# A change to a kernel

A Trainium2 kernel in Tile for eight cores. Each change is traced through the code before it is run; then its result is given, and at the end why.

## The inputs

From the reference program:

~~~python
kernel_name = 'mk_seq_preln_d2_jaxref_r8_4f5690'
~~~

The reference program's inputs, by name, type and shape, before any split over the cores:

~~~text
L0_attn_x: bfloat16 [4, 512, 256]
L0_attn_Wq: bfloat16 [256, 256]
L0_attn_bq: bfloat16 [256]
L0_attn_Wk: bfloat16 [256, 256]
L0_attn_bk: bfloat16 [256]
L0_attn_Wv: bfloat16 [256, 256]
L0_attn_bv: bfloat16 [256]
L0_attn_Wo: bfloat16 [256, 256]
L0_attn_bo: bfloat16 [256]
L0_ffn_router_w: bfloat16 [256, 64]
L0_ffn_router_bias: bfloat16 [64]
L0_ffn_wg: bfloat16 [64, 256, 64]
L0_ffn_wu: bfloat16 [64, 256, 64]
L0_ffn_wd: bfloat16 [64, 64, 256]
L0_ffn_swg: bfloat16 [2, 256, 256]
L0_ffn_swu: bfloat16 [2, 256, 256]
L0_ffn_swd: bfloat16 [2, 256, 256]
L1_attn_gamma: bfloat16 [256]
L1_attn_beta: bfloat16 [256]
L1_attn_W1: bfloat16 [128, 256]
L1_attn_b1: bfloat16 [128]
L1_attn_W2: bfloat16 [64, 128]
L1_attn_b2: bfloat16 [64]
L1_attn_W3: bfloat16 [1, 64]
L1_attn_b3: bfloat16 [1]
L1_attn_Wqkv: bfloat16 [192, 256]
L1_attn_bqkv: bfloat16 [192]
L1_attn_Wout: bfloat16 [256, 64]
L1_attn_bout: bfloat16 [256]
L1_ffn_weight: bfloat16 [256, 256]
L1_ffn_scale_weight: bfloat16 [256]
L1_ffn_bias: bfloat16 [256]
~~~

## The kernel

This version passes the check below. Parts that the changes do not touch are left out, as marked.

~~~python
import contextlib
import concourse.bass as bass
from concourse import mybir
BF = mybir.dt.bfloat16
F16 = mybir.dt.float16
F32 = mybir.dt.float32
I32 = mybir.dt.int32
ACT = mybir.ActivationFunctionType
OP = mybir.AluOpType
AX = mybir.AxisListType
GROUP = [list(range(8))]
NEG = -1.0e30
def input_shard_spec():
    return {"L0_attn_x": (("core_a", "core_b"), None, None)}
def kernel(tc, ins, outs):
# ... lines 16 to 20 left out
    def mm(o, pairs, **kw):
        n = len(pairs)
        for i, (l, r) in enumerate(pairs):
            nc.tensor.matmul(o, l, r, start=(i == 0), stop=(i == n - 1), **kw)
    with tc.sbuf_pool(name="c", bufs=1) as C, tc.sbuf_pool(name="w", bufs=2) as W:
        mes = contextlib.ExitStack()
        M = mes.enter_context(tc.sbuf_pool(name="m", bufs=1))
# ... lines 28 to 43 left out
        def ld_gu(c, eng, which=(0, 1)):
            e = slice(16 * c, 16 * c + 16)
            for wt, n in [((G, "L0_ffn_wg"), (U, "L0_ffn_wu"))[w] for w in which]:
                stg = M.tile([128, 16, 2, 64], BF, name="stg", bufs=6)
# ... lines 48 to 53 left out
        rows = C.tile([1, 4, 256], BF, name="rows")
        bvc = C.tile([128, 2], BF, name="bvc")
        ld(nc.sync, bvc[:], ins["L0_attn_bv"][:].rearrange("(p k) -> p k", k=2))
        ld(nc.sync, rows[:, 1, :], row("L0_attn_bo"))
# ... lines 58 to 74 left out
        w1n = C.tile([128, 256], BF, name="w1n")
        ld(nc.sync, w1n[:], ins["L1_attn_W1"][:, :])
# ... lines 77 to 87 left out
        ld(nc.sync, rows[:, 2, :], row("L1_attn_bout"))
        ld(nc.sync, rows[:, 3, :], row("L1_ffn_bias"))
# ... lines 90 to 107 left out
        kip = tc.keep_in_program_order
        def relayout(a, b):
            for wt, e, stg in big[a:b]:
                kip(nc.gpsimd.tensor_copy(wt[:, :, e, :], stg[:].rearrange("p e k f -> p k e f")))
        ones_w = C.tile([128, 512], BF, name="ones_w")
        nc.vector.memset(ones_w[:], 1.0)
        ones = ones_w[0:1, :]
        id32 = C.tile([128, 128], F32, name="id32")
        nc.gpsimd.memset(id32[:], 1.0)
        nc.gpsimd.affine_select(out=id32[:], in_=id32[:], pattern=[[-1, 128]], compare_op=OP.is_equal, fill=0.0, base=0, channel_multiplier=1)
# ... lines 118 to 120 left out
        nc.scalar.activation(dume[:], ones_w[:, 0:1], ACT.Exp)
        onec = C.tile([128, 1], F16, name="onec")
# ... lines 123 to 125 left out
        phalf = C.tile([128, 4], F32, name="phalf")
        nc.gpsimd.memset(phalf[:], -0.5)
        id16 = C.tile([128, 128], F16, name="id16")
        nc.vector.tensor_copy(id16[:], id32[:])
        idb = C.tile([128, 128], BF, name="idb")
        nc.vector.tensor_copy(idb[:], id32[:])
        idn = C.tile([128, 128], BF, name="idn")
        nc.vector.tensor_scalar(idn[:], id32[:], NEG, None, op0=OP.mult)
        notI = C.tile([128, 640], F32, name="notI")
        def ln_stats(src, n, name):
            st = W.tile([128, n, 6], F32, name=f"st_{name}")
            mv = W.tile([128, n, 2], F32, name=f"mv_{name}")
            rs = W.tile([128, n], F32, name=f"rs_{name}")
            for t in range(n):
                nc.vector.bn_stats(out=st[:, t, :], in_=src(t))
            for t in range(n):
                nc.vector.bn_aggr(out=mv[:, t, :], in_=st[:, t, :])
            nc.vector.tensor_scalar(rs[:], mv[:, :, 1], 1e-5, None, op0=OP.add)
            kip(nc.gpsimd.tensor_tensor(rs[:], rs[:], phalf[:, :n], op=OP.pow))
            return mv, rs
        def ln_apply(o, src, mv, rs, t):
            nc.vector.tensor_scalar(o, src, mv[:, t, 0:1], rs[:, t:t + 1], op0=OP.subtract, op1=OP.mult)
        x1 = C.tile([128, 2, 256], F32, name="x1")
        xThi = C.tile([128, 2, 256], F16, name="xThi")
        xTlo = C.tile([128, 2, 256], BF, name="xTlo")
        combT = C.tile([32, 2, 2, 128], F32, name="combT")
        k4 = C.tile([128, 8, 512], F16, name="k4")
        q4 = C.tile([128, 8, 256], F16, name="q4")
# ... lines 154 to 160 stand in the diff
        w2T = C.tile([128, 64], BF, name="w2T")
        wqkT = C.tile([128, 2, 128], F16, name="wqkT")
# ... lines 163 to 169 stand in the diff
        w3big = C.tile([128, 64], F16, name="w3big")
        wfs = C.tile([128, 2, 256], F16, name="wfs")
        gb32 = C.tile([128, 2], F32, name="gb32")
        swt32 = C.tile([128, 2], F32, name="swt32")
        pas, aes, pbs = contextlib.ExitStack(), contextlib.ExitStack(), contextlib.ExitStack()
        PS = pas.enter_context(tc.psum_pool(name="pa", bufs=4, reuse_waits="tile"))
        A = aes.enter_context(tc.sbuf_pool(name="a", bufs=1, reuse_waits="tile"))
        PBB = pbs.enter_context(tc.psum_pool(name="pab", bufs=2, reuse_waits="tile"))
        E_ = mybir.EngineType
        def pst(name, shape=(128, 512), dt=F32):
            return PS.tile(list(shape), dt, name=name, tag="s")
        pwz = pst("pwz")
        xn = A.tile([128, 4, 256], F32, name="xn")
        aThi = A.tile([128, 2, 512], F16, name="aThi")
        aTlo = A.tile([128, 2, 512], BF, name="aTlo")
        qT = A.tile([128, 2, 256], F32, name="qT")
        kT = A.tile([128, 2, 512], F32, name="kT")
        vhi = A.tile([128, 4, 256], F16, name="vhi")
        vlo = A.tile([128, 4, 256], F16, name="vlo")
        nmax = A.tile([128, 2, 4], F32, name="nmax")
        rsum = A.tile([128, 2, 4], F32, name="rsum")
        rinv = A.tile([128, 2, 4], F32, name="rinv")
        f32t = A.tile([128, 2, 256], F32, name="f32t")
        P = [A.tile([128, 4, 512], F16, name=f"P{t}") for t in range(2)]
        PT = [A.tile([128, 4, 4, 128], F16, name=f"PT{t}") for t in range(2)]
        bvb = A.tile([128, 2, 128], BF, name="bvb")
        xb = A.tile([128, 2, 256], F32, name="xb")
        xn2 = A.tile([128, 2, 256], F32, name="xn2")
        rbb = A.tile([128, 64], F32, name="rbb")
        xT0 = C.tile([128, 2, 128], F16, name="xT0")
# ... lines 200 to 203 left out
        def proj_q(m):
            pq = pst("pq")
            mm(pq[:, :256], [(wa["q"][:, k, 128 * m:128 * m + 128], hl[a][:, k, 0:256]) for k, a in order4])
            nc.vector.tensor_scalar(qT[:, m, :], pq[:, :256], bqk[:, 0, m:m + 1], 0.5, op0=OP.add, op1=OP.mult)
        def proj_k(m):
            pk = pst("pk")
            mm(pk[:], [(wa["k"][:, k, 128 * m:128 * m + 128], hl[a][:, k, :]) for k, a in order4])
# ... lines 211 to 221 left out
        def vproj(t):
            pv = pvs[t] = pst("pv")
            mm(pv[:, :256], [(hl[a][:, k, 128 * t:128 * t + 128], wa["v"][:, k, :]) for k, a in order4])
            nc.scalar.copy(vhi[:, t, :], pv[:, :256])
        def vlow(t):
            nc.vector.tensor_tensor(vlo[:, t, :], pvs[t][:, :256], vhi[:, t, :], op=OP.subtract)
        def ptrans(t, m):
            pt = pts[t, m] = pst("pt", (128, 2, 4, 128), F16)
            for g in range(2):
                for j in range(4):
                    nc.tensor.transpose(pt[:, g, j, :], P[t][:, 2 * m + g, 128 * j:128 * j + 128], id16[:])
        def pcopy(t, m):
            nc.vector.tensor_copy(PT[t][:, 2 * m:2 * m + 2], pts[t, m][:])
        def av0(t):
            pf = st_["pf", t] = pst("pf", (128, 4, 64))
            for h in range(4):
                mm(pf[:, h, :], [(PT[t][:, h, j, :], v[:, j, 64 * h:64 * h + 64]) for j in range(4) for v in (vhi, vlo)])
# ... lines 239 to 241 left out
        def feats_a(t):
            nc.vector.reciprocal(rinv[:, t, :], rsum[:, t, :])
            nc.vector.tensor_tensor(f32t[:, t, :].rearrange("p (h d) -> p h d", h=4), st_["pf", t][:], rinv[:, t, :, None].to_broadcast([128, 4, 64]), op=OP.mult)
            pfT = pst("pfT", (128, 2, 128))
            for k in range(2):
                nc.tensor.transpose(pfT[:, k, :], f32t[:, t, k::2], id32[:])
            st_["pfT", t] = pfT
        def feats_b(t):
            pfT = st_["pfT", t]
            fhi = W.tile([128, 2, 128], F16, name="fhi")
            flo = W.tile([128, 2, 128], BF, name="flo")
            nc.scalar.copy(fhi[:], pfT[:])
            nc.vector.tensor_tensor(flo[:], pfT[:], fhi[:], op=OP.subtract)
            st_["f", t] = (fhi, flo)
        def outp(t):
            po = st_["po", t] = pst("po")
            fs = st_["f", t]
            mm(po[:, :256], [(fs[a][:, k, :], wa["o"][:, k, :]) for k, a in order4])
        def resid(t):
            nc.vector.tensor_tensor(x1[:, t, :], st_["po", t][:, :256], xb[:, t, :], op=OP.add)
            st_["ln", t] = ln_stats(lambda _: x1[:, t, :], 1, "b")
        def rnorm(t):
# ... lines 264 to 266 left out
            for k in range(2):
                nc.tensor.transpose(pT2[:, k, :], xn2[:, t, k::2], id32[:])
        def rcopy(t):
            o = slice(128 * t, 128 * t + 128)
            pT2 = st_["pT2", t]
            nc.scalar.copy(xThi[:, :, o], pT2[:])
            nc.vector.tensor_tensor(xTlo[:, :, o], pT2[:], xThi[:, :, o], op=OP.subtract)
        def logits(t):
            pl = pst("pl")
            mm(pl[:, :64], [((xThi, xTlo)[a][:, k, 128 * t:128 * t + 128], rw[:, k, :]) for k, a in order4])
            nm = W.tile([128, 1], F32, name="nm")
            nc.vector.tensor_reduce(nm[:], pl[:, :64], axis=AX.X, op=OP.max, negate=True)
            nc.vector.tensor_tensor(lb[:, t, :], pl[:, :64], rbb[:], op=OP.add)
# ... lines 280 to 291 left out
        def gu_w(S_, E__, un, i, k):
            if un < 2:
                return S_[:, un, k, 128 * i:128 * i + 128]
            ep = 2 * (un - 2) + i
            return E__[:, k, 2 * ep:2 * ep + 2, :].rearrange("p e f -> p (e f)")
        def gu_half(un, pg, pu, cols, rhs):
            for pd, S_, E__ in ((pg, SG, G), (pu, SU, U)):
                for i in range(2):
                    mm(pd[:, i, cols], [(gu_w(S_, E__, un, i, k), rhs[:, k, :]) for k in range(2)])
        def heat(n):
            ph_ = pst("heat")
            for _ in range(n):
                nc.tensor.matmul(ph_[:, 0:256], ones_w[:, 0:128], ones_w[:, 0:256], start=True, stop=True)
# ... lines 305 to 307 left out
        with tc.manual_schedule(engines={E_.PE, E_.Activation, E_.DVE}):
            for _ in range(13):
                nc.tensor.matmul(pwz[:], ones_w[:, 0:128], ones_w[:], start=True, stop=True)
# ... lines 311 to 313 left out
            pTs = [PBB.tile([128, 2, 256], F32, name="pT", tag="b") for _ in range(2)]
            for t in range(4):
                ln_apply(xn[:, t, :], x_sb[:, t, :], *lns[t // 2], t % 2)
                for k in range(2):
                    nc.tensor.transpose(pTs[t // 2][:, k, 128 * (t % 2):128 * (t % 2) + 128], xn[:, t, k::2], id32[:])
            for hf in range(2):
                o = slice(256 * hf, 256 * hf + 256)
                nc.scalar.copy(aThi[:, :, o], pTs[hf][:])
# ... lines 322 to 341 left out
            mm(pbo[:, :256], [(bvb[:, k, :], wa["o"][:, k, :]) for k in range(2)] + [(ones[:, :128], rows[:, 1, :])])
            nc.vector.tensor_tensor(xb[:], x_sb[:, 0:2, :], pbo[:, None, 0:256].to_broadcast([128, 2, 256]), op=OP.add)
# ... lines 344 to 357 left out
            nc.vector.tensor_tensor(x1[:, 0, :], st_["po", 0][:, :256], xb[:, 0, :], op=OP.add)
# ... lines 359 to 361 left out
            st_["ln", 0] = ln_stats(lambda _: x1[:, 0, :], 1, "b")
# ... lines 363 to 365 left out
            nc.tensor.matmul(prb[:, :64], ones[:, :128], rb_row[:], start=True, stop=True)
# ... lines 367 to 371 left out
            nc.scalar.copy(xT0[:], st_["pT2", 0][:])
            nc.vector.tensor_copy(rbb[:], prb[:, :64])
            pbs.close()
            PG = pas.enter_context(tc.psum_pool(name="pgu", bufs=2, reuse_waits="tile"))
            rcopy(0)
            early_gu = []
            for un in range(2):
                pg = PG.tile([128, 2, 256], F32, name="pg")
                pu = PG.tile([128, 2, 256], F32, name="pu")
                gu_half(un, pg, pu, slice(0, 128), xT0)
                early_gu.append((pg, pu))
                if un == 0:
# ... lines 384 to 391 left out
        kip(g.tensor_copy(gb32[:], gb[:, 0, :]))
        kip(g.memset(w3big[:], 0.0))
        kip(g.tensor_copy(w3big[0:64, 30:31], w3c[0:64, :]))
        kip(g.tensor_copy(w3big[64:128, 31:32], w3c[64:128, :]))
        kip(g.memset(wopk[:], 0.0))
        for k in range(2):
            kip(g.tensor_copy(wopk[:, k, :].rearrange("p (r x) -> p r x", r=4)[:, :, 0:24].rearrange("p r (s d) -> p r s d", d=3)[:, :, :, 0:2],
                              won[:, k, :].rearrange("p (r s d) -> p r s d", r=4, d=2)))
        lv = lrep[:].rearrange("p (r x) -> p r x", r=4)
        iv = id32[:].rearrange("p (r x) -> p r x", r=4)
        kip(g.tensor_copy(lv[:, :, 0:24].rearrange("p r (s d) -> p r s d", d=3), iv[:, :, 2:24:3][:, :, :, None].to_broadcast([128, 4, 8, 3])))
        kip(g.tensor_copy(lv[:, :, 24:32], iv[:, :, 2:3].to_broadcast([128, 4, 8])))
        kip(g.tensor_copy(swt32[:], swt[:]))
        kip(nc.gpsimd.memset(k4[:], 1.0))
        kip(nc.gpsimd.memset(q4[:], 0.0))
        kip(nc.gpsimd.memset(v4[:], 0.0))
        kip(nc.gpsimd.memset(v4[:].rearrange("p j (r s) x -> p (j r) (s x)", r=4)[:, :, 2:2 + 35 * 7 + 1:35], 1.0))
        aes.close()
        x2 = C.tile([128, 2, 256], F32, name="x2")
        with tc.sbuf_pool(name="ms", bufs=4, reuse_waits="tile") as MS:
            acc = [pst(f"acc{t}") for t in range(2)]
            cb = MS.tile([128, 32, 256], F32, name="cb", bufs=1)
            n_units = 18
            sus, hhs, anchor = {}, {}, {}
            def gu(un):
                if un < 2:
                    pg, pu = early_gu[un]
                    gu_half(un, pg, pu, slice(128, 256), xThi[:, :, 128:256])
                else:
                    pg = PG.tile([128, 2, 256], F32, name="pg")
                    pu = PG.tile([128, 2, 256], F32, name="pu")
                    gu_half(un, pg, pu, slice(0, 256), xThi)
# ... lines 424 to 426 left out
            def mul(un, pu, sg):
                if un < 2:
                    hh = MS.tile([128, 2, 256], F16, name="hh")
                    nc.vector.tensor_tensor(hh[:], pu[:], sg[:], op=OP.mult)
                    hhs[un] = hh
                else:
                    su = MS.tile([128, 2, 256], F32, name="su")
                    anchor["dve"] = nc.vector.tensor_tensor(su[:], pu[:], sg[:], op=OP.mult).ins
                    sus[un] = su
            def selm(un):
                hh = MS.tile([128, 2, 256], F16, name="hh")
                nc.vector.tensor_tensor(hh[:], cb[:, 2 * (un - 2):2 * (un - 2) + 2, :], sus[un][:], op=OP.mult)
                hhs[un] = hh
            def down(un):
                for i in range(2):
                    dw = SD[:, 2 * un + i, :] if un < 2 else D[:, 2 * (un - 2) + i, :]
                    for t in range(2):
                        anchor["pe"] = nc.tensor.matmul(acc[t][:, :256], hhs[un][:, i, 128 * t:128 * t + 128], dw, start=(un == 0 and i == 0), stop=(un == n_units - 1 and i == 1)).ins
            def prep0():
# ... lines 446 to 450 left out
                for m in range(2):
                    nc.scalar.activation(wfs[:, m, :], wff[:, m, :], ACT.Identity, bias=wfm[:, m:m + 1])
            def prep():
                tp = PS.tile([128, 1024], BF, name="tpw", tag="s")
                for k in range(2):
                    nc.tensor.transpose(tp[:, 128 * k:128 * k + 128], w1n[:, k::2], idb[:])
                nc.tensor.transpose(tp[:, 256:320], w2n[:], idb[:64, :64])
                for k in range(2):
                    nc.vector.tensor_scalar(w1T[:, k, :], tp[:, 128 * k:128 * k + 128], gb32[:, k:k + 1], None, op0=OP.mult)
                nc.scalar.copy(w2T[:], tp[:, 256:320])
                yield
                pwc = PS.tile([128, 512], F32, name="pwc", tag="s")
                mm(pwc[:, 0:128], [(one32[:], w1T[:, k, :]) for k in range(2)])
                yield
                w1m = W.tile([128, 128], F32, name="w1m", bufs=1)
                nc.vector.tensor_scalar(w1m[:], pwc[:, 0:128], 1.0 / 256, None, op0=OP.mult)
                for k in range(2):
                    nc.vector.tensor_tensor(w1T[:, k, :], w1T[:, k, :], w1m[:], op=OP.subtract)
            st = [gu(0), gu(1)]
            for t in range(2):
                cp = cp0 if t == 0 else top4(1)
                pc = PS.tile([128, 2, 128], F32, name="pc", tag="s")
                for i in range(2):
                    nc.tensor.transpose(pc[0:32, i, :], cp[:, i].rearrange("p u e -> p (u e)"), id32[:])
                nc.vector.tensor_copy(combT[:, :, t, :], pc[0:32])
            for u in range(16):
                for e in range(2):
                    q = 2 * u + e
                    nc.sync.dma_start(out=cb[64 * e:64 * e + 64, 2 * u:2 * u + 2, :],
                                      in_=combT[q:q + 1].rearrange("p i t n -> p (i t n)")[:, None, :].to_broadcast([1, 64, 512]))
            for t in range(2):
                mul(t, *st[t])
            cnt = {"sel": 2, "down": 0}
            def moe_step(un, lag):
                pu_sg = gu(un) if un < n_units else None
                while cnt["sel"] <= un - lag and cnt["sel"] < n_units:
                    selm(cnt["sel"])
                    cnt["sel"] += 1
                while cnt["down"] <= un - lag - 1 and cnt["down"] < n_units:
                    down(cnt["down"])
                    cnt["down"] += 1
                if pu_sg:
                    mul(un, *pu_sg)
# ... lines 494 to 500 stand in the diff
                    if un in (8, 9, 10):
                        with tc.issue_after(anchor["act"]):
                            next(side[8], None)
            for t in range(2):
                nc.vector.tensor_tensor(x2[:, t, :], acc[t][:, :256], x1[:, t, :], op=OP.add)
        pas.close()
        mes.close()
        les = contextlib.ExitStack()
        LC = les.enter_context(tc.sbuf_pool(name="lc", bufs=1, reuse_waits="tile"))
        res = LC.tile([128, 2, 256], F32, name="res")
        resT = LC.tile([128, 2, 256], F16, name="resT")
        xi = LC.tile([128, 2, 256], F32, name="xi")
        px = [LC.tile([128, 512], F16, name=f"px{i}") for i in range(2)]
        every_c = LC.tile([128, 8, 256], F16, name="every_c")
        every_x = LC.tile([128, 8, 512], F16, name="every_x")
        call = LC.tile([128, 512], F16, name="call")
        af = LC.tile([128, 256], F32, name="af")
        qk16 = LC.tile([128, 512], F16, name="qk16")
        ysb = LC.tile([128, 2, 256], BF, name="ysb")
        with tc.psum_pool(name="pb", bufs=2, reuse_waits="tile") as PB, tc.psum_pool(name="pbpad", bufs=2, reuse_waits="tile") as PPAD, tc.psum_pool(name="pbw", bufs=2, reuse_waits="tile") as PW, tc.sbuf_pool(name="bs", bufs=1, reuse_waits="tile") as B:
            xl = B.tile([128, 2, 256], F32, name="xl")
            PPAD.tile([128, 512], F32, name="pad")
            st = B.tile([128, 2, 6], F32, name="st_x")
            mv = B.tile([128, 2, 2], F32, name="mv_x")
            r2 = B.tile([128, 2, 2], F32, name="r2")
            pT3 = PB.tile([128, 2, 256], F32, name="pT3", tag="s")
            x2T = B.tile([128, 2, 256], F32, name="x2T")
            kip(nc.scalar.activation(dume[:], phalf[:, 0:1], ACT.Exp))
            for t in range(2):
                for k in range(2):
                    nc.tensor.transpose(pT3[:, k, 128 * t:128 * t + 128], x2[:, t, k::2], id32[:])
                nc.vector.bn_stats(out=st[:, t, :], in_=x2[:, t, :])
                nc.scalar.copy(x2T[:, :, 128 * t:128 * t + 128], pT3[:, :, 128 * t:128 * t + 128])
            for t in range(2):
                nc.vector.bn_aggr(out=mv[:, t, :], in_=st[:, t, :])
            nc.vector.tensor_scalar(r2[:, 0, :], mv[:, :, 1], 1.0 + 1e-5, 1e-10, op0=OP.mult, op1=OP.add)
# ... lines 537 to 542 stand in the diff
                    nc.tensor.matmul(ph[:, 128 * t:128 * t + 128], w1T[:, k, :], x2T[:, k, 128 * t:128 * t + 128], start=(k == 0), stop=(k == 1))
            dg2 = B.tile([128, 2, 128], F32, name="dg2")
            nc.vector.tensor_scalar(dg2[:, 0, :], id32[:], r2[:, 0, 0:1], None, op0=OP.mult)
            nc.scalar.activation(dg2[:, 1, :], id32[:], ACT.Copy, scale=r2[:, 0, 1:2])
            prb2 = PB.tile([128, 512], F32, name="prb2", tag="u")
            for t in range(2):
                hm = nc.tensor.matmul(prb2[:, 128 * t:128 * t + 128], one32[:], dg2[:, t, :], start=True, stop=True).ins
            rb = B.tile([128, 256], F32, name="rb")
            nc.scalar.activation(rb[:], prb2[:, 0:256], ACT.Copy, scale=-1.0)
            h = B.tile([128, 256], F32, name="h")
            nc.vector.tensor_tensor(call[:, 0:256], ph[:, :256], rb[:], op=OP.mult)
            nc.vector.tensor_tensor(h[:], ph[:, :256], rb[:], op=OP.mult)
            nc.scalar.activation(af[:], h[:], ACT.Identity, scale=-1.0, bias=b1[:])
            pT4 = PB.tile([128, 2, 256], F32, name="pT4", tag="s")
            for t in range(2):
                nc.vector.tensor_scalar(xl[:, t, :], x2[:, t, :], mv[:, t, 0:1], r2[:, 0, t:t + 1], op0=OP.subtract, op1=OP.mult)
                for k in range(2):
                    hm = nc.tensor.transpose(pT4[:, k, 128 * t:128 * t + 128], xl[:, t, k::2], id32[:]).ins
            nc.scalar.copy(px[0][:], pT4[:].rearrange("p k n -> p (k n)"))
            with tc.issue_after(hm):
                tp = PW.tile([128, 1024], BF, name="tpw", tag="w")
# ... lines 564 to 573 stand in the diff
                    nc.scalar.activation(wtT[:, k, :], wraw[:, k, :], ACT.Copy, scale=gb32[:, k:k + 1])
                    for i in range(2):
                        nc.gpsimd.tensor_copy(wqkT[:, k, 64 * i:64 * i + 64].rearrange("p (r d s) -> p r d s", r=4, d=2),
                                              wtT[:, k, 64 * i:64 * i + 64].rearrange("p (r s d) -> p r d s", r=4, s=8))
                pbq = PW.tile([128, 512], F32, name="pbq", tag="w")
                mm(pbq[0:1, 0:192], [(gb[:, 1, k:k + 1], wraw[:, k, :]) for k in range(2)] + [(ones[:, 0:1], bqkv[:])])
                nc.vector.tensor_copy(bqe[:], pbq[0:1, 0:192])
                for i in range(2):
                    nc.gpsimd.tensor_copy(bqkr[:, 64 * i:64 * i + 64].rearrange("p (r d s) -> p r d s", r=4, d=2),
                                          bqe[:, 64 * i:64 * i + 64].rearrange("p (r s d) -> p r d s", r=4, s=8))
                kh = wtT[:, :, 64:128].rearrange("p k (h d) -> p k h d", d=2)
                kb = bqe[:, 64:128].rearrange("p (h d) -> p h d", d=2)
                for d in range(2):
                    nc.scalar.copy(wksT[:, :, 32 * d:32 * d + 32], kh[:, :, :, d])
                    nc.scalar.copy(bks[:, 32 * d:32 * d + 32], kb[:, :, d])
# ... lines 589 to 615 stand in the diff
                cc.remote_dma_broadcast_einops(every_x[:], px[0][:], remote_sem=s1, repeat="R p f -> S p R f")
                cc.wait_inc(s0, 16, acquire=[every_c[:]])
                cc.wait_inc(s1, 16, acquire=[every_x[:]])
            nc.vector.tensor_copy(call[:, 256:512], every_c[:, bass.ds(partner, 1), :].rearrange("p o f -> p (o f)"))
        with tc.psum_pool(name="p1", bufs=1, reuse_waits="tile") as P1, tc.sbuf_pool(name="ls", bufs=3, reuse_waits="tile") as LS, tc.sbuf_pool(name="l1", bufs=2, reuse_waits="tile") as L1:
            def at_tile():
                return P1.tile([128, 2, 512], F32, name="pat", tag="at", bufs=3)
            def av_tile(t, shape, dt, name):
                return P1.tile(shape, dt, name=name, tag="sim" if t else "av")
            tok = LC.tile([128, 4, 192], F32, name="tok")
            kmx = LC.tile([128, 2], F32, name="kmx")
            kdg = LC.tile([128, 2, 128], F32, name="kdg")
            mtab = LC.tile([128, 256], F32, name="mtab")
            qpn = LC.tile([128, 2, 2, 2, 32], F32, name="qpn")
            qab = LC.tile([128, 2, 2, 32], F32, name="qab")
            alf = LC.tile([128, 2, 8, 32], F32, name="alf")
            obd = LC.tile([128, 3, 64], F32, name="obd")
            def put_ps(ts, src):
                pm = kvs["pm"] = av_tile(ts[0], [128, 512], F32, "pm4")
                nc.tensor.transpose(pm[0:32 * len(ts), 0:128], src, id32[:])
            def put_wr(ts):
                n = 32 * len(ts)
                mT = L1.tile([64, 128], F16, name="mT")
                nc.vector.tensor_copy(mT[0:n, :], kvs["pm"][0:n, 0:128])
                for i, t in enumerate(ts):
                    for r in range(4):
                        nc.sync.dma_start(out=q4[32 * r + 2:32 * r + 3, :, 128 * t:128 * t + 128], in_=mT[32 * i + 8 * r:32 * i + 8 * r + 8, :])
            def put_shift(ts, src):
                put_ps(ts, src)
                put_wr(ts)
            kvs = {}
            def kv_start():
                nc.scalar.copy(px[1][:], every_x[:, bass.ds(partner, 1), :].rearrange("p o f -> p (o f)"))
            def kv_qk():
                pq = av_tile(0, [128, 512], F32, "pqk")
                for hf in range(2):
                    mm(pq[:, 256 * hf:256 * hf + 256], [(wqkT[:, k, :], px[hf][:, 256 * k:256 * k + 256]) for k in range(2)] + [(bqkr[:], ones[:, 0:256])])
                nc.scalar.copy(qk16[:], pq[:])
# ... lines 654 to 657 left out
            def kv_ks():
                psk = kvs["psk"] = av_tile(0, [128, 512], F32, "psk")
                for hf in range(2):
                    mm(psk[:, 256 * hf:256 * hf + 256], [(wksT[:, k, :], px[hf][:, 256 * k:256 * k + 256]) for k in range(2)] + [(bks[:], ones[:, 0:256])])
            def kv_mx():
                nc.vector.tensor_reduce(kmx[:, 0:1], kvs["psk"][:], axis=AX.X, op=OP.max)
                nc.vector.tensor_reduce(kmx[:, 1:2], kvs["psk"][:], axis=AX.X, op=OP.min, negate=True)
            def kv_tok(h):
                pv = av_tile(0, [128, 2, 192], F32, "pv4")
                for j in (2 * h, 2 * h + 1):
                    mm(pv[:, j % 2, :], [(px[h][:, 256 * k + 128 * (j % 2):256 * k + 128 * (j % 2) + 128], wtT[:, k, :]) for k in range(2)] + [(ones[:, :128], bqe[:])])
                nc.scalar.copy(tok[:, 2 * h:2 * h + 2, :], pv[:])
            def kv_dg():
                for i in range(2):
                    nc.scalar.activation(kdg[:, i, :], id32[:], ACT.Copy, scale=kmx[:, i:i + 1])
            def kv_tab():
                pkb = av_tile(0, [128, 512], F32, "pkb")
                nc.tensor.matmul(pkb[:, 0:256], one32[:], kdg[:].rearrange("p a b -> p (a b)"), start=True, stop=True)
                nc.scalar.copy(mtab[:], pkb[:, 0:256])
            def kv_v():
                vs = tok[:, :, 128:192].rearrange("p j (r s d) -> p j r s d", r=4, d=2)
                for d in range(2):
                    for j in range(4):
                        kip(nc.gpsimd.tensor_copy(v4[:, j].rearrange("p (r s) x -> p r (s x)", r=4)[:, :, d:d + 35 * 7 + 1:35], vs[:, j, :, :, d]))
            def kv_q():
# ... lines 683 to 685 left out
                for d in range(2):
                    nc.vector.tensor_tensor(qab[:, :, d, :], qpn[:, 0, :, 1 - d, :], qpn[:, 1, :, 1 - d, :], op=OP.add)
# ... lines 688 to 698 left out
            def kv_d():
                nc.vector.tensor_reduce(obd[:, 0, :].rearrange("p (t h) -> p t h", t=2), alf[:].rearrange("p t d h -> p t h d"), axis=AX.X, op=OP.add)
                nc.vector.tensor_scalar(obd[:, 1, :], obd[:, 0, :], -0.63, None, op0=OP.mult)
                nc.vector.tensor_scalar(obd[:, 2, :], obd[:, 0, :], -1.0, 80.0 / 0.7071067811865476, op0=OP.mult, op1=OP.add)
# ... lines 703 to 706 left out
            nc.gpsimd.tensor_scalar(notI[:, 128:256], id32[:], -1.0, 1.0, op0=OP.mult, op1=OP.add)
            zer16 = LC.tile([128, 128], F16, name="zer16")
# ... lines 709 to 713 left out
            def half(n):
                t, s, cp = n // 32, (n % 32) // 2, n % 2
                base = 128 * t + 2 * s
                def relu_pair(eng, c4, e, name, bufs):
                    pr = LS.tile([128, 512], F16, name=name, bufs=bufs)
                    eng.tensor_scalar(pr[:], call[:], af[:, base + 32 * c4 + e:base + 32 * c4 + e + 1], 0.0, op0=OP.add, op1=OP.max)
# ... lines 720 to 722 left out
                if cp == 0:
                    zts[n // 2] = LS.tile([128, 4, 512], F16, name="zt", bufs=5)
# ... lines 725 to 732 left out
                pz = at_tile()
# ... lines 734 to 740 left out
            def relu_dve(n):
                cp = n % 2
                nc.vector.tensor_scalar(zts[n // 2][:, 2 * cp:2 * cp + 2, :], pzs[n][:], b2[:], 0.0, op0=OP.add, op1=OP.max)
            def third(n):
# ... lines 745 to 747 left out
                if s == 0:
                    psims[t] = P1.tile([128, 512], F32, name="psim", tag="sim")
                for c4 in range(4):
                    nc.tensor.matmul(psims[t][32 * c4:32 * c4 + 32, :], w3big[:, 30 - 2 * s:62 - 2 * s], zts[n // 2][:, c4, :], start=(s == 0), stop=(s == 15), skip_group_check=True)
            def close(t):
                sim = L1.tile([128, 512], F32, name="sim", bufs=1)
                nc.vector.scalar_tensor_tensor(sim[:], psims[t][:], b3[:], notI[:, 128 - 128 * t:640 - 128 * t], op0=OP.add, op1=OP.mult)
                sims[t] = sim
            sels, unTs, slTs, okt = {}, {}, {}, LC.tile([128, 2, 2], F16, name="okt")
            bad = LC.tile([1, 1], F32, name="bad")
            badi = LC.tile([1, 1], I32, name="badi")
            def select(t):
                sim = sims[t]
                wk = L1.tile([128, 512], F32, name="wk", bufs=1)
# ... lines 762 to 774 left out
            def flip(t):
                pmt = av_tile(t, [128, 1024], BF, "pmt")
                for j in range(4):
                    nc.tensor.transpose(pmt[:, 128 * j:128 * j + 128], sels[t][:, 128 * j:128 * j + 128], idb[:])
                kvs["pmt"] = pmt
            def flip_copy(t):
                pmt = kvs["pmt"]
# ... lines 782 to 784 left out
            def inverse(t):
                unT = LC.tile([128, 4, 128], BF, name=f"unT{t}")
                nc.scalar.activation(unT[:].rearrange("p a b -> p (a b)"), kvs["pmt"][:, :512], ACT.Identity, scale=-1.0, bias=1.0)
                unTs[t] = unT
            def true_shift(t):
                mask = L1.tile([128, 512], BF, name="mask", bufs=1)
                nc.vector.tensor_scalar(mask[:], sels[t][:], 1.0, -NEG, op0=OP.subtract, op1=OP.mult)
                mx = L1.tile([128, 4, 8], F32, name="mx")
                junk = L1.tile([128, 512], BF, name="junk", bufs=1)
                for s in range(8):
                    for rp in range(2):
                        pa = at_tile()
# ... lines 797 to 799 left out
                        for ri in range(2):
                            r = 2 * rp + ri
                            nc.vector.tensor_tensor_reduce(out=junk[:], in0=pa[:, ri, :], in1=mask[:], scale=1.0, scalar=-3.0e38, op0=OP.add, op1=OP.max, accum_out=mx[:, r, s:s + 1])
# ... lines 803 to 805 left out
            def block(t, j, sh, rp, masked, keep=False):
                pa = at_tile()
# ... lines 808 to 815 left out
                pe = LS.tile([128, 2, 4, 128], BF, name="pel" if keep else "pe", bufs=12 if keep else 10)
                nc.scalar.activation(pe[:].rearrange("p a b c -> p (a b c)"), pa[:].rearrange("p a b -> p (a b)"), ACT.Exp, scale=0.7071067811865476)
                return pe
            def warm(t, k):
                for i in range(k):
                    nc.tensor.matmul(pavs[t][:, 256:512], zer[:], ones_w[:, 0:256], start=False, stop=False, skip_group_check=True)
# ... lines 822 to 827 left out
                    for r in range(4):
                        nc.tensor.matmul(pav[32 * r:32 * r + 32, :128], v4[:, j, 8 * r + 4 * sh + si, :], pes[r // 2][:, r % 2, si, :],
                                         start=first and si == 0, stop=last and si == 3, skip_group_check=True)
            order = [(j, sh) for j in range(4) for sh in range(2)]
            ext = LC.tile([128, 2, 2], F32, name="ext")
            pokt = {}
            def finish(t, pav):
                avs = L1.tile([128, 128], F32, name="avs")
                nc.vector.tensor_copy(avs[:], pav[:, :128])
                plr = at_tile()
                nc.tensor.matmul(plr[:, 0, 0:128], lrep[:], avs[:], start=True, stop=True)
                pf = av_tile(t, [128, 512], F32, "pf")
                nc.tensor.matmul(pf[:, 0:256], id32[:], res[:, t, :], start=True, stop=False, skip_group_check=True)
                for k in range(2):
                    nc.tensor.matmul(pf[:, 256:512], resT[:, k, 128 * t:128 * t + 128], wfT[:, k, :], start=False, stop=False, skip_group_check=True)
                yield
                rec = L1.tile([128, 128], F32, name="rec")
                nc.vector.reciprocal(rec[:], plr[:, 0, 0:128])
                aoT = L1.tile([128, 128], F16, name="aoT")
                nc.vector.tensor_tensor(aoT[:], avs[:], rec[:], op=OP.mult)
                nc.tensor.matmul(pf[:], aoT[:], woX[:], start=False, stop=True, skip_group_check=True)
                nc.vector.tensor_reduce(ext[:, 0, t:t + 1], rec[:], axis=AX.X, op=OP.max)
                nc.vector.tensor_reduce(ext[:, 1, t:t + 1], rec[:], axis=AX.X, op=OP.min)
                if t == 1:
                    kip(nc.gpsimd.tensor_scalar(okt[:, 0, :], ext[:, 0, :], 1.0e32, None, op0=OP.is_lt))
                    kip(nc.gpsimd.tensor_scalar(okt[:, 1, :], ext[:, 1, :], 1.0e-37, None, op0=OP.is_gt))
                yield
# ... lines 855 to 861 stand in the diff
                    nc.vector.reduce_sum(bad[:], pok[0:1, 0, 0:4], axis=AX.X)
                    nc.vector.tensor_scalar(badi[:], bad[:], 512.0, None, op0=OP.is_lt)
                yield
                nc.vector.scalar_tensor_tensor(ysb[:, t, :], pf[:, 256:512], rs[:, 0:1], x3b[:], op0=OP.mult, op1=OP.add)
            def run(g):
                for _ in g:
                    pass
            avq = {0: [], 1: []}
            pavs, navs = {}, {0: 0, 1: 0}
            def push(t, b, pe):
                j, sh, rp = b
                avq[t].append((j, sh, rp, pe))
            def pop_av(t, keep=0):
                while len(avq[t]) - keep >= 2:
                    (j, sh, _, p0), (_, _, _, p1) = avq[t].pop(0), avq[t].pop(0)
                    if navs[t] == 0:
# ... lines 878 to 883 stand in the diff
                early, b0, b1_ = [], list(blocks), list(blocks)
                EARLY = {38, 39, 40, 42, 43, 44, 46, 47, 48, 50, 51, 52}
                T0 = {54, 55, 56, 58, 59, 60}
                pend = []
                KEEP0 = 30
                def keep_busy(t):
                    nc.tensor.matmul(psims[t][0:64, :], zer16[:, 0:64], call[:], start=False, stop=False, skip_group_check=True)
                def next_block(t, masked=False, keep=False):
                    b = (b0, b1_)[t].pop(0)
                    return b, block(t, *b, masked, keep)
                for n in range(64):
                    half(n)
                    if KEEP0 <= n <= 36:
                        keep_busy(0)
                    if n >= 40:
                        keep_busy(1)
                        if 41 <= n < 54:
                            keep_busy(1)
                    if 5 <= n < 38:
                        third(n - 5)
                    if n == 38:
                        close(0)
                    if n == 39:
                        third(33)
                    if n >= 39:
                        third(n - 5)
                    if n - 3 in RELU_DVE:
                        relu_dve(n - 3)
                    for f in kv_at.get(n, ()):
                        f()
                    if 39 <= n < 53:
                        next(s0, None)
                    if n == 53:
# ... lines 917 to 924 stand in the diff
                        pend.append(next_block(0))
                    if n >= 60:
                        for i in range(2):
                            if pend:
                                b, pe = pend.pop(0)
                                push(0, b, post(0, b[0], pe, None if i else nc.gpsimd))
                    if n in (61, 63):
                        pop_av(0)
                x0 = next_block(0)
                for n in range(59, 64):
                    third(n)
                close(1)
                run(s1)
                push(0, x0[0], post(0, x0[0][0], x0[1], nc.gpsimd))
                push(0, *next_block(0, True))
                for i in range(4):
                    b, pe = next_block(0, i == 3)
                    push(0, b, post(0, b[0], pe, nc.gpsimd) if i < 3 else pe)
                    push(0, *next_block(0, True))
                    if i == 3:
                        flip(1)
# ... lines 946 to 951 stand in the diff
                posted = {i: post(1, early[i][0][0], early[i][1], nc.gpsimd) for i in pool_posts}
                pop_av(0)
                f0 = finish(0, pavs[0])
                def do_early(*idx):
                    for i in idx:
                        b, pe = early[i]
                        if i not in posted:
                            posted[i] = post(1, b[0], pe)
                def av_early(*idx):
                    for i in idx:
                        push(1, early[i][0], posted[i])
                    pop_av(1)
                late = [next_block(1, True) for _ in range(3)]
                do_early(0, 1, 2, 3)
                next(f0)
                late += [next_block(1, True)]
                av_early(0, 1, 2, 3)
                do_early(4, 5, 6)
                av_early(4, 5)
                next(f0)
                do_early(8, 10)
                for b, pe in late[:2]:
                    push(1, b, pe)
                pop_av(1)
                av_early(6, 7)
                for b, pe in late[2:]:
                    push(1, b, pe)
                pop_av(1)
# ... lines 980 to 1008 left out
~~~

## The check

Each version is built for the chip and then run in the instruction-level simulator with its race detector on. The run must end, and the outputs must be finite and agree with the reference within bounds. A version can fail by a data race, a semaphore race, a deadlock, NaN or inf, wrong values, a read of memory that it has not written, or a refusal by the build. The simulator fills memory that was never written with NaN and refuses most reads of bytes that still belong to an earlier tile. Tile gives a tile its slot at its first write; tiles of one tag take their slots in the order in which the code first writes them, while other ready work may be reordered; a deadlock over slots is found when the kernel is built.

## Change 1, to the kernel above

~~~diff
--- before.py
+++ after.py
@@ -154,7 +154,8 @@
         v4 = C.tile([128, 4, 32, 32], F16, name="v4")
         w1T = C.tile([128, 2, 128], F32, name="w1T")
         wff = C.tile([128, 2, 256], F32, name="wff")
-        fbb = C.tile([128, 256], F32, name="fbb")
+        bfb = C.tile([128, 512], F32, name="bfb")
+        fbb, bob = bfb[:, 0:256], bfb[:, 256:512]
         wksT = C.tile([128, 2, 128], F16, name="wksT")
         bks = C.tile([1, 128], F16, name="bks")
         bqe = C.tile([1, 192], F16, name="bqe")
@@ -163,7 +164,6 @@
         wtT = C.tile([128, 2, 192], F16, name="wtT")
         woX = C.tile([128, 512], F16, name="woX")
         wopk = C.tile([128, 2, 128], BF, name="wopk")
-        bob = C.tile([128, 256], F32, name="bob")
         lrep = C.tile([128, 128], F32, name="lrep")
         wfT = C.tile([128, 2, 256], F16, name="wfT")
         bqkr = C.tile([1, 128], F16, name="bqkr")
@@ -494,7 +494,7 @@
             with tc.manual_schedule(engines={E_.PE, E_.DVE}):
                 side = {5: prep0(), 8: prep()}
                 for un in range(2, n_units + 2):
-                    moe_step(un, 2 if un < 7 else 1)
+                    moe_step(un, 3 if un < 6 else 2 if un < 9 else 1)
                     if un in (5, 6):
                         with tc.issue_after(anchor["act"]):
                             next(side[5], None)
@@ -537,6 +537,9 @@
             nc.gpsimd.tensor_tensor(r2[:, 0, :], r2[:, 0, :], phalf[:, 0:2], op=OP.pow)
             nc.vector.tensor_scalar(r2[:, 1, :], mv[:, :, 1], 1e-5, None, op0=OP.add)
             kip(nc.gpsimd.tensor_tensor(r2[:, 1, :], r2[:, 1, :], phalf[:, 0:2], op=OP.pow))
+            pwv = PB.tile([128, 512], F32, name="pwv", tag="u")
+            for _ in range(4):
+                kip(nc.tensor.matmul(pwv[:], w1n[:, 0:128], ones_w[:], start=True, stop=True))
             ph = PB.tile([128, 512], F32, name="ph", tag="s")
             for t in range(2):
                 for k in range(2):
@@ -564,10 +567,6 @@
                 for k in range(2):
                     for m in range(2):
                         nc.tensor.transpose(tp[:, 384 + 192 * k + 96 * m:384 + 192 * k + 96 * m + 96], wqn[:, m, k::2], idb[:96, :96])
-                for k in range(2):
-                    nc.tensor.transpose(tp[:, 768 + 128 * k:768 + 128 * k + 128], wopk[:, k, :], idb[:])
-                for k in range(2):
-                    nc.scalar.copy(woX[:, k:256:2], tp[:, 768 + 128 * k:768 + 128 * k + 128])
                 wraw = B.tile([128, 2, 192], BF, name="wraw", bufs=1)
                 for k in range(2):
                     nc.scalar.copy(wraw[:, k, :], tp[:, 384 + 192 * k:384 + 192 * k + 192])
@@ -589,27 +588,12 @@
                     op = (OP.add, OP.subtract)[d]
                     nc.gpsimd.tensor_tensor(wksT[:, :, 64 + 32 * d:96 + 32 * d], kh[:, :, :, 0], kh[:, :, :, 1], op=op)
                     nc.gpsimd.tensor_tensor(bks[:, 64 + 32 * d:96 + 32 * d], kb[:, :, 0], kb[:, :, 1], op=op)
-                pfb = PW.tile([128, 512], F32, name="pfb", tag="w")
-                nc.tensor.matmul(pfb[:, 0:256], ones[:, :128], rows[:, 3, :], start=True, stop=True)
-                nc.tensor.matmul(pfb[:, 256:512], ones[:, :128], rows[:, 2, :], start=True, stop=True)
-                nc.scalar.copy(fbb[:], pfb[:, 0:256])
-                nc.scalar.copy(bob[:], pfb[:, 256:512])
-                tp2 = PW.tile([128, 1024], F16, name="tpf", tag="w")
-                for k in range(2):
-                    for m in range(2):
-                        nc.tensor.transpose(tp2[:, 256 * k + 128 * m:256 * k + 128 * m + 128], wfs[:, m, k::2], id16[:])
-                nc.scalar.copy(wfT[:].rearrange("p a b -> p (a b)"), tp2[:, 0:512])
-                pww = PW.tile([128, 512], F32, name="pww", tag="w")
-                mm(pww[:, 0:256], [(wopk[:, k, :], wfT[:, k, :]) for k in range(2)])
-                nc.scalar.copy(woX[:, 256:512], pww[:, 0:256])
-            pxr = PB.tile([128, 2, 256], F32, name="pxr", tag="u")
             for t in range(2):
                 nc.vector.tensor_scalar(xi[:, t, :], x2[:, t, :], mv[:, t, 0:1], r2[:, 1, t:t + 1], op0=OP.subtract, op1=OP.mult)
                 nc.vector.tensor_tensor(xi[:, t, :], xi[:, t, :], x2[:, t, :], op=OP.add)
-                nc.vector.tensor_tensor(res[:, t, :], xi[:, t, :], bob[:], op=OP.add)
-                for k in range(2):
-                    nc.tensor.transpose(pxr[:, k, 128 * t:128 * t + 128], res[:, t, k::2], id32[:])
-            nc.scalar.copy(resT[:], pxr[:])
+            pwu = PB.tile([128, 512], F32, name="pwu", tag="u")
+            for _ in range(8):
+                kip(nc.tensor.matmul(pwu[:], w1n[:, 0:128], ones_w[:], start=True, stop=True))
             with tc.collective(replica_groups=GROUP, shared_outs=[every_c[:], every_x[:]], sems=2) as cc:
                 s0, s1 = cc.sems
                 cc.remote_dma_broadcast_einops(every_c[:], call[:, 0:256], remote_sem=s0, repeat="R p f -> S p R f")
@@ -855,7 +839,7 @@
                 mv, rs = ln_stats(lambda _: pf[:, 0:256], 1, "f")
                 yield
                 x3b = L1.tile([128, 256], F32, name="x3b")
-                nc.vector.tensor_tensor(x3b[:], pf[:, 0:256], fbb[:], op=OP.add)
+                nc.vector.tensor_tensor(x3b[:], pf[:, 0:256], fbb, op=OP.add)
                 if t == 1 and not pokt:
                     pok = pokt["p"] = at_tile()
                     nc.tensor.matmul(pok[0:1, 0, 0:4], onec[:], okt[:].rearrange("p a t -> p (a t)"), start=True, stop=True)
@@ -878,6 +862,34 @@
                         pavs[t] = av_tile(t, [128, 512], F32, "pav")
                     av(pavs[t], j, sh, [p0, p1], navs[t] == 0, navs[t] == 7)
                     navs[t] += 1
+            def late_bias():
+                pfb = kvs["pfb"] = av_tile(0, [128, 512], F32, "pfb")
+                nc.tensor.matmul(pfb[:, 0:256], ones[:, :128], rows[:, 3, :], start=True, stop=True)
+                nc.tensor.matmul(pfb[:, 256:512], ones[:, :128], rows[:, 2, :], start=True, stop=True)
+            def late_copy():
+                nc.vector.tensor_copy(bfb[:], kvs["pfb"][:])
+            def late_res():
+                for t in range(2):
+                    nc.vector.tensor_tensor(res[:, t, :], xi[:, t, :], bob, op=OP.add)
+            def late_a():
+                pwo = P1.tile([128, 2048], BF, name="pwo", tag="at", bufs=3)
+                for k in range(2):
+                    nc.tensor.transpose(pwo[:, 128 * k:128 * k + 128], wopk[:, k, :], idb[:])
+                ptf = P1.tile([128, 2048], F16, name="ptf", tag="at", bufs=3)
+                for k in range(2):
+                    for m in range(2):
+                        nc.tensor.transpose(ptf[:, 256 * k + 128 * m:256 * k + 128 * m + 128], wfs[:, m, k::2], id16[:])
+                for k in range(2):
+                    nc.scalar.copy(woX[:, k:256:2], pwo[:, 128 * k:128 * k + 128])
+                nc.scalar.copy(wfT[:].rearrange("p a b -> p (a b)"), ptf[:, 0:512])
+            def late_b():
+                px2 = at_tile()
+                for t in range(2):
+                    for k in range(2):
+                        nc.tensor.transpose(px2[:, 0, 256 * k + 128 * t:256 * k + 128 * t + 128], res[:, t, k::2], id32[:])
+                mm(px2[:, 1, 0:256], [(wopk[:, k, :], wfT[:, k, :]) for k in range(2)])
+                nc.scalar.copy(resT[:].rearrange("p k n -> p (k n)"), px2[:, 0, :])
+                nc.scalar.copy(woX[:, 256:512], px2[:, 1, 0:256])
             blocks = [(j, sh, rp) for j, sh in order for rp in range(2)]
             with tc.manual_schedule(engines={E_.PE, E_.Activation, E_.DVE}):
                 s0, s1 = select(0), select(1)
@@ -917,8 +929,14 @@
                         flip(0)
                     if n == 56:
                         flip_copy(0)
+                    if n == 58:
+                        inverse(0)
+                    if n == 59:
+                        late_bias()
                     if n == 60:
-                        inverse(0)
+                        late_copy()
+                    if n == 62:
+                        late_res()
                     if n in EARLY:
                         early.append(next_block(1, keep=True))
                     if n in T0:
@@ -946,6 +964,10 @@
                         flip_copy(1)
                         inverse(1)
                     pop_av(0, 2)
+                    if i == 0:
+                        late_a()
+                    if i == 1:
+                        late_b()
                     if i < 3:
                         warm(0, 4)
                 pool_posts = (7, 9, 11)
~~~

### Trace

1. Hunks in order.
   - `fbb`, `bob` become halves of one tile `bfb` [128,512] F32 in pool C.
   - `moe_step` lag goes from 2 (un<7), 1 to 3 (un<6), 2 (un<9), 1. It touches the tags `su`, `hh` of MS (4 slots).
   - `pwv` (PB, tag u) gets four `kip` matmuls.
   - The `wopk` transposes and the `woX` even-column copies leave the `tpw` block.
   - `pfb`, `tpf`, `pww`, `pxr` blocks go; `pwu` (tag u) gets eight matmuls.
   - `finish` reads `fbb` as an access pattern.
   - `late_bias`, `late_copy`, `late_res`, `late_a`, `late_b` are defined.
   - Inside the 64-step loop `inverse(0)` moves from n=60 to n=58; bias at 59, copy at 60, res at 62. In the tail, `late_a` at i=0 and `late_b` at i=1.

2. `bfb`: 256+256 F32 columns replace two tiles of 256, so the bytes are equal. Writer: `nc.vector.tensor_copy(bfb[:], kvs["pfb"][:])`. `pfb` columns 0:256 take `rows[:, 3, :]` (ffn bias), 256:512 take `rows[:, 2, :]` (bout). `fbb` is the first half and `bob` the second, the same pairing as the removed copies. The later reads use the bare names, which are already sliced.

3. Lag: can `su` or `hh` outlive four slots and stall a fixed order on PE and DVE? By hand, with sel starting at 2 and down at 0:
   - un=2, 3: no selm, no down; su2, su3.
   - un=4: sel bound 1, down bound 0: down(0); su4.
   - un=5: selm(2), down(1); then su5. Live su: 3, 4, 5, with su2 just read; four slots suffice.
   - un=6, lag 2: selm(3), selm(4), down(2), down(3). hh order is 0,1,2,3,4, so hh4 reuses the slot of hh0, and down(0) stood at un=4, earlier on PE. su6 reuses su2, read at un=5.
   - un=7: selm(5), hh5 over hh1, down(1) done at un=5; down(4).
   - un=8: selm(6), down(5).
   - un=9, lag 1: selm(7), selm(8); hh8 over hh4, whose down(4) stood at un=7. down(6), down(7).
   - un=18: selm(17), down(16). un=19: down(17).
   Every reuse awaits an instruction earlier in both orders. `stop=(un == n_units - 1 and i == 1)` is still reached.

4. Could the later down upset the tag order of PS "s"? `acc` is now first written at un=4 instead of un=3. The `pc` tiles precede the loop, and `next(side[5], None)` first comes at un=5, after `moe_step(5)`. So acc is still written before any tile that `prep0` or `prep` takes. The lines of `prep0` that are left out cannot be checked. PG with two slots: gu(un) needs mul(un-2), which closes step un-2; that mul waits on gu and the activation of its own step. No cycle.

5. `pwv`: stationary `w1n[:, 0:128]` BF [128,128], moving `ones_w` BF [128,512], output 512 F32, one bank. `w1n` is in pool C, loaded by `ld`. Each matmul has start and stop, and nothing reads the bank. Tag u order is pwv, prb2, pwu over two slots: pwu reuses the slot of pwv, whose only accessors are its own four matmuls. All are on TensorE, where the Trainium skill (TensorE: Matmul & The Clock Gate) says matmuls start and complete in program order. Nothing depends on pwu before the collective.

6. Removed blocks: `tp` columns 768:1024 lose writer and reader together; `wraw` copies read 384 to 767, still written. `resT`, `res`, `wfT`, `woX` lose their early writers. Printed readers in `finish`: `res`, `resT`, `wfT` in its first part, `woX` in its second. These sit after the i loop: `f0 = finish(0, pavs[0])`, first advanced by `next(f0)`. So late_res (n=62), late_a and late_b all precede them. Sources survive the close of pool bs: `xi`, `res`, `resT` in LC; `wopk`, `wfs`, `bfb` in C.

7. Tag "av", one slot. flip(0) at n=53 writes pmt; flip_copy(0) at 56 and inverse(0) at 58 read it. Does pfb at 59 take the slot with a reader of pmt still to come? With inverse at its old place, 60, PE would have waited on an ACT instruction further on; the move to 58 puts that reader first. late_copy at 60 is the only reader of pfb. `pav` of t=0 comes from pop_av at n=61, by which time n=60 and n=61 have pushed entries; it waits for the DVE copy of n=60, which waits for the PE matmuls of n=59. No cycle. Whether the table `kv_at` puts another av tile at 59 or 60 is left out.

8. `unTs[0]` now exists from n=58, before the first `post(0, ...)` at n=60. kvs["pfb"] is a separate key from "pmt", so `flip(1)` later does not disturb it.

9. pfb matmuls: two start=True groups in one bank. The second clears has_written bits, but the Trainium skill (PSUM) says bits and not data are cleared, and the first group adds nothing more. K=1 rows: `ones[:, :128]` and `rows` both on partition 0.

10. late_a: pwo [128,2048] BF and ptf [128,2048] F16 are 4096 B, the same two banks as an at tile of [2,512] F32; 3×2+1+1 is 8 banks. Slot wait at i=0: the unmasked and the masked block precede, then pwo takes the third slot and ptf the slot of the unmasked block, whose `Exp` stands earlier on ACT. The two ACT copies follow. The next block reuses the masked one's slot, also read earlier. PE never waits on an ACT instruction written after it.

11. Transposes: BF into BF with idb, F16 into F16 with id16, unit-step outputs of 128 elements. The skill's pair rule for 2-byte transposes (PSUM) holds, offsets 128k being even. `woX[:, k:256:2]` is an SBUF write, so the narrow PSUM rule does not apply.

12. late_b: `px2[:, 0, 256 * k + 128 * t:...]` against resT flattened "p k n -> p (k n)": k=1, t=1 gives 384, that is k=1, n=128. Correct. Bank 0 holds F32 transposes, bank 1 the mm with wfT written by late_a; Tile tracks that dependence. ACT may read bank 0 while PE writes bank 1: different banks, no collision. `res` is F32 with id32.

13. late_res: both operands in SBUF and F32 on VectorE, all on partitions from 0, so no quadrant mismatch. `bob` was written two iterations earlier on DVE, a tracked dependence. The removed `res` line computed the same sum in the same order.

14. Weighing: no certain fault found. The riskiest access is pfb in the single av slot at n=59; it closes with `if n == 58: inverse(0)` before it and `late_copy()` at 60 ahead of `pop_av(0)` at 61. Residual risk lies in left-out lines (`kv_at`, `prep0`), with a slot deadlock the likeliest failure. The forecast is that the version passes.

Verdict before the run: it passes the check (chance of passing: 88 in 100).

### Result

The version passed the check.

## Why change 1 passed

A near version deadlocked:

~~~text
concourse.bass_interp.DeadlockException: Deadlock detected!
Tile pfb_2519 (needed by I-2520, InstMatmult from kernel.py::867) is waiting for a slot of tag 'av' of pool 'p1' (bufs=1); all of that tag's slots are held by pmt_2409.
If the tiles on a line above must be live at the same time, raise bufs= for their tag or give some of them another tag.
Core 0, ins I-2521, InstMatmult from kernel.py::868 deadlocked waiting for instruction I-2520, InstMatmult from kernel.py::867 to start in instruction I-2521
Core 0, ins I-2534, InstMatmult from kernel.py::720 deadlocked waiting for instruction I-2521, InstMatmult from kernel.py::868 to start in instruction I-2534
[cut]
~~~

From that version to this one:

~~~diff
--- before.py
+++ after.py
@@ -930,9 +930,9 @@
                     if n == 56:
                         flip_copy(0)
+                    if n == 58:
+                        inverse(0)
+                    if n == 59:
+                        late_bias()
                     if n == 60:
-                        inverse(0)
-                    if n == 57:
-                        late_bias()
-                    if n == 58:
                         late_copy()
                     if n == 62:
~~~

The place most easily broken is tag `av` of pool `p1`, which the near version's message gives as `bufs=1`. `flip(0)` at n=53 puts `pmt` in that slot; its readers are `flip_copy(0)` at n=56 and `inverse(0)`. The new `late_bias()` takes a `pfb` tile of the same tag.

In the near version `late_bias()` stood at n=57 and `inverse(0)` at n=60. The block runs under `tc.manual_schedule` for PE, Activation and DVE, so their written order is kept. The `pfb` matmul then needed a slot that `pmt` could give up only after the activation of n=60. The message names both tiles: `pfb_2519` waits for tag `av`, held by `pmt_2409`, and a matmul behind it on PE waits too. Likely the ring closes through later PE work that feeds an activation standing before `inverse(0)`; the cut list does not print that part.

Here `if n == 58: inverse(0)` puts the last reader of `pmt` before `late_bias()` at n=59, and `late_copy()` at n=60 reads `pfb` before `pop_av(0)` at n=61 can take the slot for `pav`. The deciding rule, slots held until the last reader, comes from the message and the code.

On a chip. No chip run of this version is shown, and a pass in the simulator leaves that open.

The trace in hindsight. The forecast was right. Step 7 decided it: it asks whether `pmt` still has a reader when `pfb` comes, names n=60 as the old place of `inverse(0)` and closes with the move to 58. Its "one slot" is confirmed by the near version's message.

Step 10 is false in "The two ACT copies follow": `late_a` issues three, two into `woX` and one into `wfT`. Its slot count stands, since the last two blocks before `late_a()` at i=0 are `next_block(0, i == 3)` and `next_block(0, True)`. Step 1 is false in "even-column copies": `woX[:, k:256:2]` with k=0 and k=1 covers the even and the odd columns of the first 256.

Steps 4 and 7 left `prep0` and `kv_at` open as left-out lines; the pass settles both for this build.

To carry over. When a tile is added to a single-slot tag inside a manually scheduled block, find the last reader of the tile that holds the slot and check that it is written before the new tile's first write.
